# A change to a kernel

A Trainium2 kernel in raw Bass. Each change is traced through the code before it is run; then its result is given, and at the end why.

## The inputs

From the reference program:

~~~python
kernel_name = 'mk_macaron_d1_jaxref_r8_57b42b'
~~~

The reference program's inputs, by name, type and shape:

~~~text
L0_attn_x: float32 [32, 256, 128]
L0_attn_W_qk: float32 [128, 256]
L0_attn_b_qk: float32 [256]
L0_attn_W_v: float32 [128, 256]
L0_attn_b_v: float32 [256]
L0_attn_W_g: float32 [128, 256]
L0_attn_b_g: float32 [256]
L0_attn_W_o: float32 [256, 128]
L0_attn_b_o: float32 [128]
L0_ffn_Wfc_s: float32 [128, 512]
L0_ffn_bfc_s: float32 [512]
L0_ffn_Wproj_s: float32 [512, 128]
L0_ffn_bproj_s: float32 [128]
L0_ffn_Wr: float32 [128, 8]
L0_ffn_Wfc: float32 [8, 128, 512]
L0_ffn_bfc: float32 [8, 512]
L0_ffn_Wproj: float32 [8, 512, 128]
L0_ffn_bproj: float32 [8, 128]
~~~

## The kernel

This version passes the check below. Parts that the changes do not touch are left out, as marked.

~~~python
import math
from contextlib import ExitStack
import numpy as np
import concourse.bass as bass
from concourse import mybir
F32 = mybir.dt.float32
F32R = mybir.dt.float32r
U32 = mybir.dt.uint32
I32 = mybir.dt.int32
ALU = mybir.AluOpType
ACT = mybir.ActivationFunctionType
AX = mybir.AxisListType
ds = bass.ds
P = 128
SEQ = 256
TB = SEQ // P
HEADS, KD, VD = 16, 8, 16
VB = HEADS * VD
HID = 512
NE = 8
EX = NE + 1
JOB = 512
SUB = JOB // P
CH = HID // P
TOKENS = 32 * SEQ
SEQS = TOKENS // SEQ
BLOCKS = TOKENS // P
HALF = BLOCKS // 2
TILES = TOKENS // JOB
GRAIN = JOB // 2
MOST = TOKENS // 2 // GRAIN
PAIR_JOBS = NE // 2
HALF_JOBS = -(-(TOKENS // GRAIN + NE - 1) // 2)
ENTRIES = HALF_JOBS + PAIR_JOBS
JOBS = 2 * HALF_JOBS
LN_EPS = 1e-5
RMS_EPS = float(np.finfo(np.float32).eps)
DENOM_LO, DENOM_HI = 1.0, 50000.0
UP_RING, G_RING = 3, 8
PAIRS = HEADS // 2
QUADS, A_RING = HEADS // 4, 2
# ... lines 42 to 47 stand in the diff
CAUSAL = 3 * P
ROW = 2 * HID
C_ID, C_BEFORE, C_IOTA = 0, P, 2 * P
C_LOWER = C_IOTA + NE
C_FULL = C_LOWER + NE * NE
C_EVEN = C_FULL + MOST
C_ENTRY = C_EVEN + PAIR_JOBS
C_END = C_ENTRY + 2 * ENTRIES
def job_order():
    shared = [("shared", t) for t in range(TILES)]
    pairs, whole = ([[("routed", HALF_JOBS * half + k) for k in ks] for half in range(2)]
                    for ks in (range(PAIR_JOBS), range(PAIR_JOBS, HALF_JOBS)))
    routed_order = []
    for half in range(2):
        for i, pair in enumerate(pairs[half]):
            routed_order += [pair] + whole[half][3 * i:3 * i + 3]
        routed_order += whole[half][3 * PAIR_JOBS:]
    assert sorted(routed_order) == sorted(pairs[0] + whole[0] + pairs[1] + whole[1])
    jobs, routed_before, shared_before, sets_before = [], 0, 0, 0
    for layer in range(2):
        order = shared[:SHARED_FIRST[layer]] + routed_order + shared[SHARED_FIRST[layer]:]
        for at, (kind, k) in enumerate(order):
            routed = kind == "routed"
            pair = routed and k % HALF_JOBS < PAIR_JOBS
            sets = range(sets_before, sets_before + (2 if pair else 1 if routed else 0))
            entry = ENTRIES * (k // HALF_JOBS) + (2 * (k % HALF_JOBS) if pair else k % HALF_JOBS + PAIR_JOBS)
            jobs.append({"n": len(jobs), "layer": layer, "routed": routed, "k": k, "half": k // HALF_JOBS if routed else None,
                         "first": at == 0, "last": at == len(order) - 1, "ordinal": routed_before if routed else shared_before,
                         "pair": pair, "sets": sets, "entry": entry})
            routed_before += routed
            shared_before += not routed
            sets_before += len(sets)
    return jobs
def set_users(jobs):
    return {s: (job, i) for job in jobs for i, s in enumerate(job["sets"])}
def down_schedule(jobs):
    users, slots, last = set_users(jobs), {}, -1
    for s, (job, i) in sorted(users.items()):
        free = users[s - 2][0]["n"] + 2 if s >= 2 else 0
        at = min(max(job["n"], free, last + (i > 0)), job["n"] + 1)
        assert at >= free
        slots.setdefault(at, []).append(s)
        last = at
    return slots
def ffn_programs(nc, m):
    sb, pb, sem = m["placed"]("ffn", m["region"]), m["bank"], m["sem"]
    jobs = job_order()
    of_layer = [[job for job in jobs if job["layer"] == layer] for layer in range(2)]
    routed_jobs = [job for job in jobs if job["routed"]]
    users, down_slots = set_users(jobs), down_schedule(jobs)
    x, w_hi, w_lo, ident = m["x"], m["w_hi"], m["w_lo"], m["ident"][:]
    slot, gate, ring, wr, biases = m["slot"], m["gate"], m["ring"], m["wr"], m["biases"]
    eps, half_neg, euler, egap = m["eps"], m["half_neg"], m["euler"], m["egap"]
    xn = sb("xn", [P, BLOCKS, P])
    again = m["placed"]("ffn_again", m["region"])
    w_up = [again("w_up2", [P, 2, HID], F32R)]
    w_down = [sb("w_down0", [P, 2, HID], F32R), again("w_down1", [P, 2, HID], F32R)]
    w_up = [sb(f"w_up{i}", [P, 2, HID], F32R) for i in range(2)] + w_up
    big_even = m["placed"]("ffn_big", m["region"] + 4 * (BLOCKS * P + 6 * HID))("big0", [P, 3 * JOB])
    h = [sb(f"h{i}", [P, 2 * JOB]) for i in range(4)]
    const, ones = sb("const", [P, C_END]), sb("ones", [P, P])
    before = const[:, C_BEFORE:C_BEFORE + P]
    xf = [sb(f"xf{i}", [P, JOB]) for i in range(2)]
    xj = [sb(f"xj{i}", [P, SUB, P]) for i in range(2)]
    stats = [sb(f"stats{i}", [P, SUB, 6]) for i in range(2)]
    mv = [sb(f"mv{i}", [P, SUB, 2]) for i in range(2)]
    veps, rstd = sb("veps", [P, SUB]), [sb(f"rstd{i}", [P, SUB]) for i in range(2)]
    mv1, veps1, rstd1, shifted = sb("mv1", [P, HALF, 2]), *(sb(n, [P, HALF]) for n in ("veps1", "rstd1", "shifted"))
    logits = sb("logits", [P, HALF, NE])
    gap, egap1 = sb("gap", [P, BLOCKS]), sb("egap1", [P, BLOCKS])
    best = [sb(f"best{i}", [P, HALF]) for i in range(2)]
    number, total, counts = sb("number", [P, HALF]), sb("total", [P, NE]), sb("counts", [P, NE])
    parts_of, start, end = (sb(n, [P, 2, NE]) for n in ("parts_of", "start", "end"))
    first_slot, whole_slots, shift = (sb(n, [P, NE]) for n in ("first_slot", "whole_slots", "shift"))
    pairs, above = sb("pairs", [P, 2, NE, NE]), sb("above", [P, PAIR_JOBS])
    pad, over, slot_f = sb("pad", [P, 1]), sb("over", [P, ENTRIES]), sb("slot_f", [P, BLOCKS])
    expert, table = sb("expert", [P, ENTRIES]), sb("table", [P, 2 * ENTRIES], I32)
    x_hi, x_lo = sb("x_hi", [P, JOB], F32R), sb("x_lo", [P, JOB], F32R)
    h_hi = [sb(f"h_hi{i}", [P, 2 * JOB], F32R) for i in range(2)]
    h_lo = [sb(f"h_lo{i}", [P, 2 * JOB], F32R) for i in range(2)]
    bias_up = [sb(f"bias_up{i}", [P, CH]) for i in range(UP_SETS)]
    bias_down = [sb(f"bias_down{i}", [P, 1]) for i in range(2)]
    y_sb, y_rows = xf[0], sb("y_rows", [P, SUB, P])
    staging = m["placed"]("ffn_stage", m["region"] + 4 * BLOCKS * P)
    stage = [staging(f"stage{i}", [P, ROW])[:] for i in range(STAGES)]
    up_ps = [pb(i) for i in range(UP_RING)]
    y_ps, t_ps, b_ps = pb(3), pb(4), pb(5)
    turn_ps, r_ps = pb(6), pb(7)
    logits_ps, counts_ps, total_ps = r_ps[:, 0:HALF * NE], r_ps[0:BLOCKS, HALF * NE:HALF * NE + NE], r_ps[:, HALF * NE + NE:HALF * NE + 2 * NE]
    loaded_x = [sem(f"loaded_x{i}") for i in range(3)]
    loaded_small, loaded_const = sem("loaded_small"), sem("loaded_const")
    loaded_w = [sem(f"loaded_w{i}") for i in range(STAGES)]
    w_hi_done, w_lo_done = sem("w_hi_done"), sem("w_lo_done")
    cleared, stored, preset = [sem(f"cleared{i}") for i in range(2)], sem("stored"), sem("preset")
    var_eps1, rstd1_done, shift_done = sem("var_eps1"), sem("rstd1_done"), sem("shift_done")
    stats_step, var_eps, rstd_done, xn_done = sem("stats_step"), sem("var_eps"), sem("rstd_done"), sem("xn_done")
    xn_turned, xf_done, logits_done = sem("xn_turned"), sem("xf_done"), sem("logits_done")
    route, gap_done, egap_done, gate_step = sem("route"), sem("gap_done"), sem("egap_done"), sem("gate_step")
    counted, placed, totalled = sem("counted"), sem("placed"), sem("totalled")
    table_done, slots_done = sem("table_done"), sem("slots_done")
    x_loaded = [sem(f"x_loaded{i}") for i in range(2)]
    x_turned, x_hi_done, x_lo_done = sem("x_turned"), sem("x_hi_done"), sem("x_lo_done")
    m["x_turned"] = x_turned
    up_ready, down_ready = [sem(f"up_ready{i}") for i in range(UP_SETS)], sem("down_ready")
    up_done, gelu_done, hi_done, lo_done = sem("up_done"), sem("gelu_done"), sem("hi_done"), sem("lo_done")
    down_half, y_taken, y_turned = sem("down_half"), sem("y_taken"), sem("y_turned")
    rows_done, y_stored, x_updated = sem("rows_done"), m["y_stored"], sem("x_updated")
    scattered, gathered, combined = [sem(f"scattered{i}") for i in range(2)], m["gathered"], sem("combined")
    STATS = 2 * SUB
    counted_here = {"updates": 0, "combined": 0}
    def rows_of(dram, job):
        at = SUB * (job["k"] % HALF_JOBS)
        return dram[job["half"]][:, at:at + SUB, :]
    def up_weights_at(s):
        return 48 * (s // UP_SETS + 1)
    def norms_over(layer):
        return {"scattered": 16 * BLOCKS * (layer + 1), "turned": JOBS * layer + TILES * layer + HALF_TILES}
    def gathers(layer, half):
        first = BLOCKS * (2 * layer + half)
        return range(first, first + BLOCKS)
    def block_and_choice(k):
        return k // BLOCKS % 2 * HALF + k % BLOCKS // 2, k % 2
    def sync_const(sp):
        sp.dma_start(const[:], m["const_dram"]).then_inc(loaded_const, 16)
    def sync_load(sp):
        sp.dma_start(x[:, 0:2 * SUB, :], m["x_dram"][:, 0:2 * SUB, :]).then_inc(loaded_x[0], 16)
        sp.dma_start(ident, m["ident_dram"]).then_inc(loaded_small, 16)
        sync_const(sp)
        for dst, src in ((wr[:], m["wr_dram"]), (biases[:], m["bias_dram"])):
            sp.dma_start(dst, src).then_inc(loaded_small, 16)
        sp.dma_start(x[:, 2 * SUB:HALF, :], m["x_dram"][:, 2 * SUB:HALF, :]).then_inc(loaded_x[1], 16)
        sync_weights(sp, 0)
        sp.dma_start(x[:, HALF:, :], m["x_dram"][:, HALF:, :]).then_inc(loaded_x[2], 16)
        sync_clear(sp, 0)
        for e in range(1, STAGES):
            sync_weights(sp, e)
        sync_clear(sp, 1)
        for e in range(STAGES, EX):
            sync_weights(sp, e)
        sp.wait_ge(w_lo_done, EX)
    def sync_weights(sp, e):
        if e >= STAGES:
            sp.wait_ge(w_lo_done, e - STAGES + 1)
        up, down = m["w_dram"][e]
        sp.dma_start(stage[e % STAGES][:, 0:HID], up).then_inc(loaded_w[e % STAGES], 16)
        sp.dma_start(stage[e % STAGES][:, HID:].rearrange("p (c n) -> p c n", c=CH), down).then_inc(loaded_w[e % STAGES], 16)
    def sync_clear(sp, half):
        if half == 0:
            sp.wait_ge(preset, 2)
        for t in range(HALF_JOBS):
            sp.dma_start(m["x_slots"][half][:, SUB * t:SUB * (t + 1), :], y_rows[:]).then_inc(cleared[half], 16)
    def load_job(sp, job):
        ordinal = job["ordinal"]
        if ordinal >= 2:
            sp.wait_ge(x_turned, routed_jobs[ordinal - 2]["n"] + 1)
        sp.wait_ge(scattered[job["half"]], 16 * BLOCKS * (job["layer"] + 1))
        sp.dma_start(xj[ordinal % 2][:], rows_of(m["x_slots"], job)).then_inc(x_loaded[ordinal % 2], 16)
    def place_up(sp, job):
        sp.wait_ge(table_done, 2 * job["layer"] + job["half"] + 1)
        for at, s in enumerate(job["sets"]):
            e = sp.value_load(table[0:1, job["entry"] + at:job["entry"] + at + 1], min_val=1, max_val=NE)
            if s >= UP_SETS:
                sp.wait_ge(gelu_done, CH * (users[s - UP_SETS][0]["n"] + 1))
            if s % UP_SETS == 2:
                sp.wait_ge(scattered[0], norms_over(job["layer"])["scattered"])
                sp.wait_ge(x_turned, norms_over(job["layer"])["turned"])
            for i, part in enumerate((w_hi, w_lo)):
                sp.dma_start(w_up[s % UP_SETS][:, i, :].bitcast(F32), part[:, ds(e, 1), 0:HID].squeeze(1).bitcast(F32))\
                  .then_inc(up_ready[s % UP_SETS], 16)
            sp.dma_start(bias_up[s % UP_SETS][:], biases[:, ds(e, 1), 0:CH].squeeze(1)).then_inc(up_ready[s % UP_SETS], 16)
    def sync_jobs(sp, layer):
        for job in of_layer[layer]:
            if job["routed"]:
                load_job(sp, job)
                place_up(sp, job)
    def sync_store(sp, half):
        for t in range(half * TILES // 2, (half + 1) * TILES // 2):
            sp.wait_ge(combined, gathers(1, half)[0] + 2 * SUB * (t - half * TILES // 2 + 1))
            sp.wait_ge(x_updated, TILES + t + 1)
            sp.dma_start(m["out_dram"][:, SUB * t:SUB * (t + 1), :], x[:, SUB * t:SUB * (t + 1), :]).then_inc(stored, 16)
    def sync_end(sp):
        sp.wait_ge(stored, 16 * TILES)
        for half in range(2):
            sp.wait_ge(cleared[half], 16 * HALF_JOBS)
        sp.wait_ge(y_stored, 16 * 2 * JOBS)
    def turn_rows(pe, layer, t):
        at = TILES * layer + t
        pe.wait_ge(xn_done, SUB * (at + 1))
        in_head = t < HALF_TILES
        back = 2 if in_head else 1
        if at >= back:
            pe.wait_ge(xf_done, at - back + 1)
        if t == HALF_TILES:
            pe.wait_ge(slots_done, 2 * layer + 1)
        bank = t_ps if in_head and t % 2 == 0 else turn_ps
        for j in range(SUB):
            last = pe.transpose(bank[:, j * P:(j + 1) * P], xn[:, SUB * t + j, :], ident)
        last.then_inc(xn_turned, 1)
    def score_rows(pe, layer, t):
        pe.wait_ge(xf_done, TILES * layer + t + 1)
        if t == HALF_TILES:
            pe.wait_ge(route, PLACE * 2 * layer + ROUTE + 3)
        for j in range(SUB):
            cols = slice((SUB * (t % HALF_TILES) + j) * NE, (SUB * (t % HALF_TILES) + j + 1) * NE)
            last = pe.matmul(logits_ps[:, cols], xf[t % 2 if t < HALF_TILES else 1][:, j * P:(j + 1) * P], wr[:], start=True, stop=True)
        last.then_inc(logits_done, 1)
    def count_rows(pe, q):
        chosen = chosen_of(q)
        pe.wait_ge(loaded_const, 16 * (q // 2 + 1))
        pe.wait_ge(route, PLACE * q + ROUTE)
        for e in range(NE):
            last = pe.matmul(counts_ps[:, e:e + 1], chosen[:, e, :], ones[:, 0:1], start=True, stop=True)
        last.then_inc(counted, 1)
    def place_rows(pe, q):
        chosen, ahead = chosen_of(q), ahead_of(q)
        pe.wait_ge(route, PLACE * q + ROUTE + 2)
        pe.matmul(total_ps, ones[0:BLOCKS, :], counts[0:BLOCKS, :], start=True, stop=True).then_inc(totalled, 1)
        pe.matmul(turn_ps, before, chosen.rearrange("p e c -> p (e c)"), start=True, stop=False)
        pe.matmul(turn_ps, ones[0:BLOCKS, :], ahead.rearrange("p e c -> p (e c)"), start=False, stop=True).then_inc(placed, 1)
    def tensor_route(pe, layer):
        if layer == 0:
            pe.wait_ge(loaded_small, 48)
        for t in range(HALF_TILES):
            turn_rows(pe, layer, t)
            if t:
                score_rows(pe, layer, t - 1)
        score_rows(pe, layer, HALF_TILES - 1)
        count_rows(pe, 2 * layer)
        place_rows(pe, 2 * layer)
    def tensor_between(pe, layer, i):
        t = HALF_TILES + i - TURN_AT
        if HALF_TILES <= t - 1 < TILES:
            score_rows(pe, layer, t - 1)
        if HALF_TILES <= t < TILES:
# ... lines 282 to 288 left out
    def tensor_jobs(pe, layer):
        def turn(job):
            if job["routed"]:
                pe.wait_ge(x_loaded[job["ordinal"] % 2], 16 * (job["ordinal"] // 2 + 1))
            else:
                pe.wait_ge(xn_done, SUB * (TILES * layer + job["k"] + 1))
# ... lines 295 to 297 left out
            last.then_inc(x_turned, 1)
# ... lines 299 to 345 left out
            pe.wait_ge(w_lo_done, 1)
        turn(mine[0])
        for i, job in enumerate(mine):
            up(job)
            if i + 1 < len(mine):
                turn(mine[i + 1])
            if i >= 2:
                back(mine[i - 2])
            if i >= 1:
                down(mine[i - 1])
            tensor_between(pe, layer, i)
        back(mine[-2])
        down(mine[-1])
        back(mine[-1])
    def take_turned(act, layer, t):
        at = TILES * layer + t
        act.wait_ge(xn_turned, at + 1)
        in_head = t < HALF_TILES
        back = 2 if in_head else 1
        if at >= back:
            act.wait_ge(logits_done, at - back + 1)
        act.activation(xf[t % 2 if in_head else 1][:], t_ps if in_head and t % 2 == 0 else turn_ps, ACT.Copy).then_inc(xf_done, 1)
    def round_weights(act, e):
        act.wait_ge(loaded_w[e % STAGES], 32 * (e // STAGES + 1))
        act.activation(w_hi[:, e, :], stage[e % STAGES], ACT.Copy).then_inc(w_hi_done, 1)
    def scalar_route(act, layer):
        if layer == 0:
            act.wait_ge(loaded_small, 48)
        for t in range(HALF_TILES):
            take_turned(act, layer, t)
            if layer == 0 and t == 3:
                round_weights(act, 0)
    def scalar_between(act, layer, i):
        t = HALF_TILES + i
        if t < TILES:
            act.wait_ge(shift_done, layer + 1)
            for j in range(SUB):
                n = SUB * t + j
                act.activation(xn[:, n, :], x[:, n, :], ACT.Identity, bias=shifted[:, n - HALF:n - HALF + 1],
                               scale=rstd1[:, n - HALF:n - HALF + 1]).then_inc(xn_done, 1)
        t = HALF_TILES + i - TURN_AT - 1
        if HALF_TILES <= t < TILES:
            take_turned(act, layer, t)
        if layer == 0 and 1 <= i - SPLIT_AT < EX:
            round_weights(act, i - SPLIT_AT)
    def scalar_jobs(act, layer):
        def take_x(job):
            n = job["n"]
            act.wait_ge(x_turned, n + 1)
            if n:
                act.wait_ge(up_done, CH * n)
            act.activation(x_hi[:], t_ps, ACT.Copy).then_inc(x_hi_done, 1)
        def place_down(s):
            job, at = users[s]
            act.wait_ge(table_done, 2 * layer + job["half"] + 1)
            if layer == 0:
                act.wait_ge(w_lo_done, EX)
            if s % 2:
                act.wait_ge(scattered[0], norms_over(layer)["scattered"])
                act.wait_ge(x_turned, norms_over(layer)["turned"])
            e = act.value_load(table[0:1, job["entry"] + at:job["entry"] + at + 1], min_val=1, max_val=NE)
            if s >= 2:
                act.wait_ge(y_taken, users[s - 2][0]["n"] + 1)
            for i, part in enumerate((w_hi, w_lo)):
                act.activation(w_down[s % 2][:, i, :], part[:, ds(e, 1), HID:].squeeze(1), ACT.Copy)
            act.activation(bias_down[s % 2][:], biases[:, ds(e, 1), CH:CH + 1].squeeze(1), ACT.Copy).then_inc(down_ready, 1)
        def hidden(job):
            n = job["n"]
            bias = [bias_up[s % UP_SETS][:] for s in job["sets"]] or [biases[:, 0, 0:CH]]
            for c in range(CH):
                if c % 2 == 0 and n >= 2:
                    act.wait_ge(lo_done, 2 * n - 3 + c // 2)
                act.wait_ge(up_done, CH * n + c + 1)
                to = h[2 * (n % 2) + c // 2][:, (c % 2) * JOB:(c % 2 + 1) * JOB]
                for cols, added in zip(shares(job), bias):
                    last = act.activation(to[:, cols], up_ps[c % UP_RING][:, cols], ACT.Gelu_apprx_tanh, bias=added[:, c:c + 1])
                last.then_inc(gelu_done, 1)
                if c == 1:
                    for s in down_slots.get(n, ()):
                        if users[s][0]["layer"] == layer:
                            place_down(s)
        def take_y(job):
            n = job["n"]
            act.wait_ge(down_half, 2 * n + 2)
            if job["routed"]:
                act.wait_ge(down_ready, job["sets"][-1] + 1)
            if not job["first"]:
                act.wait_ge(y_turned, n)
            bias = [bias_down[s % 2][:] for s in job["sets"]] or [biases[:, 0, CH:CH + 1]]
            for cols, added in zip(shares(job), bias):
                last = act.activation(y_sb[:, cols], y_ps[:, cols], ACT.Identity, bias=added)
            last.then_inc(y_taken, 1)
        def take_rows(job):
            act.wait_ge(y_turned, job["n"] + 1)
            if job["ordinal"]:
                act.wait_ge(y_stored, 16 * job["ordinal"])
            else:
                for half in range(2):
                    act.wait_ge(cleared[half], 16 * HALF_JOBS)
            act.activation(y_rows[:].rearrange("p j c -> p (j c)"), b_ps, ACT.Copy).then_inc(rows_done, 1)
            act.wait_ge(rows_done, job["ordinal"] + 1)
            act.dma_start(rows_of(m["y_slots"], job), y_rows[:]).then_inc(y_stored, 16)
        mine = of_layer[layer]
        take_x(mine[0])
        for i, job in enumerate(mine):
            if i >= 2:
                take_y(mine[i - 2])
            hidden(job)
            if i + 1 < len(mine):
                take_x(mine[i + 1])
            if i >= 2 and mine[i - 2]["routed"]:
                take_rows(mine[i - 2])
            scalar_between(act, layer, i)
        take_y(mine[-2])
        for s in down_slots.get(mine[-1]["n"] + 1, ()):
            if users[s][0]["layer"] == layer:
                place_down(s)
        if mine[-2]["routed"]:
# ... lines 464 to 480 left out
    def ahead_of(q):
        return third(q, 1)[0:BLOCKS, :].rearrange("p (e c) -> p e c", e=NE)
    def row_stats(dve, layer, t):
        at, scaled = TILES * layer + t, HALF_TILES * layer + t
        if layer == 0:
            dve.wait_ge(loaded_x[0 if t < 2 else 1 if t < HALF_TILES else 2], 16)
        if t < HALF_TILES and scaled >= 2:
# ... lines 488 to 491 left out
        for j in range(SUB):
            to = mv[t % 2][:, j, :] if t < HALF_TILES else mv1[:, SUB * (t - HALF_TILES) + j, :]
# ... lines 494 to 497 left out
    def vector_between(dve, layer, i, routing):
        if layer == 0 and 2 <= i - SPLIT_AT < EX + 1:
            split_weights(dve, i - SPLIT_AT - 1)
        for _ in range(ROUTING_STEPS.get(i, 0)):
            next(routing, None)
    def choose_and_place(dve, q):
        layer, half = q // 2, q % 2
# ... lines 505 to 513 left out
        if half:
            if layer:
                dve.wait_ge(combined, gathers(layer, 0)[0])
# ... lines 517 to 520 left out
        dve.wait_ge(logits_done, TILES * layer + HALF_TILES * (half + 1))
# ... lines 522 to 548 left out
        dve.tensor_copy(counts[0:BLOCKS, :], counts_ps).then_inc(route, 1)
        spread = [BLOCKS, NE, BLOCKS]
        dve.tensor_tensor(ahead, counts_ps.unsqueeze(2).to_broadcast(spread), before[0:BLOCKS, 0:BLOCKS].unsqueeze(1).to_broadcast(spread),
# ... lines 552 to 622 left out
        by_column = [P, NE, BLOCKS]
# ... lines 624 to 641 left out
        dve.tensor_copy(slot[:, half * BLOCKS:(half + 1) * BLOCKS], slot_f[:]).then_inc(slots_done, 1)
    def vector_route(dve, layer):
        for t in range(HALF_TILES):
# ... lines 645 to 649 left out
        normalise(dve, layer, HALF_TILES - 1)
        middle = HALF_TILES + 6
        for t in range(HALF_TILES, middle):
            row_stats(dve, layer, t)
        for step, _ in enumerate(choose_and_place(dve, 2 * layer)):
            if step == ROUTE:
                for t in range(middle, TILES):
# ... lines 657 to 659 left out
    def normalise(dve, layer, t):
        dve.wait_ge(rstd_done, HALF_TILES * layer + t + 1)
# ... lines 662 to 673 left out
    def combine(dve, k):
        n, choice = block_and_choice(k)
        dve.wait_ge(gathered[k % G_RING], 16 * (k // G_RING + 1))
        dve.wait_ge(x_updated, counted_here["updates"])
        if choice:
            dve.wait_ge(combined, k)
        dve.scalar_tensor_tensor(x[:, n, :], ring[:, k % G_RING, :], gate[:, choice, n:n + 1], x[:, n, :],
                                 ALU.mult, ALU.add).then_inc(combined, 1)
        counted_here["combined"] = k + 1
    def vector_jobs(dve, layer, meanwhile):
# ... lines 684 to 691 left out
            if n:
                dve.wait_ge(down_half, 2 * n - 1 + s)
            dve.tensor_copy(h_hi[s][:], buf[:]).then_inc(hi_done, 1)
            dve.wait_ge(hi_done, 2 * n + s + 1)
            dve.tensor_tensor(h_lo[s][:], buf[:], h_hi[s][:].bitcast(F32), ALU.subtract).then_inc(lo_done, 1)
        def update(job):
            t = job["k"]
            dve.wait_ge(y_turned, job["n"] + 1)
            if counted_here["combined"]:
                dve.wait_ge(combined, counted_here["combined"])
            rows = x[:, SUB * t:SUB * (t + 1), :].rearrange("p j c -> p (j c)")
            dve.scalar_tensor_tensor(rows, b_ps, 0.5, rows, ALU.mult, ALU.add).then_inc(x_updated, 1)
            counted_here["updates"] += 1
        mine, routing = of_layer[layer], choose_and_place(dve, 2 * layer + 1)
        split_x(mine[0])
        for i, job in enumerate(mine):
            if i + 1 < len(mine):
                split_x(mine[i + 1])
            if i >= 2 and not mine[i - 2]["routed"]:
                update(mine[i - 2])
            split_h(job, 0)
            split_h(job, 1)
            vector_between(dve, layer, i, routing)
            meanwhile(i)
        for job in mine[-2:]:
            if not job["routed"]:
                update(job)
    def row_scale(pool, layer, t):
        at, scaled = TILES * layer + t, HALF_TILES * layer + t
        pool.wait_ge(stats_step, STATS * (at + 1))
        if scaled:
            pool.wait_ge(rstd_done, scaled)
        pool.tensor_tensor(veps[:], mv[t % 2][:, :, 1], eps[:], ALU.add).then_inc(var_eps, 1)
        pool.wait_ge(var_eps, scaled + 1)
        if at >= 2:
            pool.wait_ge(xn_done, SUB * (at - 1))
        pool.tensor_tensor(rstd[t % 2][:], veps[:], half_neg[:], ALU.pow).then_inc(rstd_done, 1)
    def pool_route(pool, layer):
        if layer == 0:
            pool.wait_ge(preset, 1)
        for t in range(HALF_TILES):
            row_scale(pool, layer, t)
        pool.wait_ge(stats_step, STATS * TILES * (layer + 1))
        if layer:
            pool.wait_ge(xn_done, SUB * TILES * layer)
        pool.tensor_tensor(veps1[:], mv1[:, :, 1], eps[:, 0:1].to_broadcast([P, HALF]), ALU.add).then_inc(var_eps1, 1)
        pool.wait_ge(var_eps1, layer + 1)
        pool.tensor_tensor(rstd1[:], veps1[:], half_neg[:, 0:1].to_broadcast([P, HALF]), ALU.pow).then_inc(rstd1_done, 1)
    def slots_of(half, k):
        col = half * BLOCKS + (k % 2) * HALF + k // 2
        return bass.IndirectOffsetOnAxis(ap=slot[:, col:col + 1], axis=0)
    def pool_scatter(pool, q):
        layer, half = q // 2, q % 2
        pool.wait_ge(slots_done, q + 1)
        pool.wait_ge(xn_done, SUB * (TILES * layer + HALF_TILES * (half + 1)))
# ... lines 747 to 752 stand in the diff
        pool.wait_ge(gap_done, q + 1)
        pool.tensor_tensor(egap[:, rows], euler[:, rows], gap[:, rows], ALU.pow).then_inc(egap_done, 1)
    def pool_gather(pool, k):
        layer, half = k // (2 * BLOCKS), k // BLOCKS % 2
        pool.wait_ge(y_stored, 16 * (JOBS * layer + HALF_JOBS * (half + 1)))
        if k >= G_RING:
            pool.wait_ge(combined, k - G_RING + 1)
        pool.indirect_dma_start(ring[:, k % G_RING, :], None, m["y_slot_rows"][half], slots_of(half, k % BLOCKS))\
            .then_inc(gathered[k % G_RING], 16)
    return {"sync_const": sync_const, "sync_load": sync_load, "sync_jobs": sync_jobs, "sync_store": sync_store, "sync_end": sync_end,
            "tensor_route": tensor_route, "tensor_jobs": tensor_jobs, "scalar_route": scalar_route, "scalar_jobs": scalar_jobs,
            "vector_preset": vector_preset, "vector_route": vector_route, "vector_gates": vector_gates, "combine": combine,
            "vector_jobs": vector_jobs, "pool_route": pool_route, "pool_scatter": pool_scatter, "pool_gather": pool_gather,
            "gathers": gathers}
def retention_programs(nc, m):
    sb, pb = m["placed"]("ret", m["region"]), m["bank"]
    def sem(n):
        return m["sem"]("ret_" + n)
    seqs = SEQS
    x, ident = m["x"], m["ident"][:]
    parts = sb("parts", [P, 2, 2, SEQ], F32R)
    x_hi = [sb(f"x_hi{i}", [P, SEQ], F32R) for i in range(2)]
    x_lo = [sb(f"x_lo{i}", [P, SEQ], F32R) for i in range(2)]
    v = [sb(f"v{i}", [P, TB, PAIRS, 3, VD]) for i in range(2)]
    r_turned = sb("r_turned", [P, TB * VB])
    mask = sb("mask", [P, 2 * P])
    decay = sb("decay", [P, 2, SEQ])
    wqk_hi = sb("wqk_hi", [P, 2 * P], F32R)
    wqk_lo = sb("wqk_lo", [P, 2 * P], F32R)
    wvg_hi = sb("wvg_hi", [P, 2 * VB], F32R)
    wvg_lo = sb("wvg_lo", [P, 2 * VB], F32R)
    wo = sb("wo", [P, VB // P, P])
    bvg = sb("bvg", [P, 2 * VB])
    bo = sb("bo", [P, P])
    f = sb("f", [P, 2, SEQ])
    sums = sb("sums", [P, SEQ])
    bqk = sb("bqk", [P, 2])
    pick = sb("pick", [P, 32 + QUADS - 1])
    eps = sb("eps", [P, TB])
    half_neg = sb("half_neg", [P, TB])
    power = sb("power", [P, TB * HEADS])
    w_qk, w_vg = sums, f[:].rearrange("p k t -> p (k t)")
    xn = sb("xn", [P, TB, P])
    carrier = sb("carrier", [P, 1])
    stats = sb("stats", [P, TB, 6])
    mv = sb("mv", [P, TB, 2])
    veps = sb("veps", [P, TB])
    rstd = sb("rstd", [P, TB])
    qk = [sb(f"qk{i}", [P, QUADS, 2, SEQ], F32R) for i in range(2)]
    gates = [sb(f"gates{i}", [P, TB, VB]) for i in range(3)]
    masked = [sb(f"masked{i}", [P, 4, CAUSAL]) for i in range(QUADS)]
    absed = [sb(f"absed{i}", [P, 4, CAUSAL]) for i in range(A_RING)]
    r_sb = [sb(f"r_sb{i}", [P, TB * VB]) for i in range(2)]
    square = sb("square", [P, TB * VB])
    denom = sb("denom", [P, TB * HEADS])
    ssum = sb("ssum", [P, TB * HEADS])
    gated_t = square
# ... lines 810 to 812 left out
    loaded = sem("loaded")
    split_hi, split_lo, preset = sem("split_hi"), sem("split_lo"), sem("preset")
    stats_step, var_eps, rstd_done, xn_done = sem("stats_step"), sem("var_eps"), sem("rstd_done"), sem("xn_done")
    bias_added = sem("bias_added")
    xn_turned, x_hi_done, x_lo_done = sem("xn_turned"), sem("x_hi_done"), sem("x_lo_done")
    qk_projected, v_projected, g_projected = sem("qk_projected"), sem("v_projected"), sem("g_projected")
    f_done, hi_done, lo_done = sem("f_done"), sem("hi_done"), sem("lo_done")
    qk_spread, qk_loaded = sem("qk_spread"), sem("qk_loaded")
    v_done, g_done = sem("v_done"), sem("g_done")
    scored, mask_done, off_done, mixed = sem("scored"), sem("mask_done"), sem("off_done"), sem("mixed")
    abs_done, summed = sem("abs_done"), sem("summed")
    sums_taken, sums_turned = sem("sums_taken"), sem("sums_turned")
    r_evicted, r_back, r_taken, square_done = sem("r_evicted"), sem("r_back"), sem("r_taken"), sem("square_done")
    norm_step, root_done, r_gated, norm_applied = sem("norm_step"), sem("root_done"), sem("r_gated"), sem("norm_applied")
    gated_turned, gated_t_done, out_done, x_updated = sem("gated_turned"), sem("gated_t_done"), sem("out_done"), sem("x_updated")
    jobs_over = 16 * JOBS
# ... lines 829 to 835 left out
    def sync_load(sp):
        sp.wait_ge(m["x_turned"], TILES + JOBS)
# ... lines 838 to 842 left out
    def sync(sp):
        def spread(b, par):
            sp.wait_ge(lo_done, b + 1)
            if not first(b):
                sp.wait_ge(qk_loaded, 16 * b)
            for copy in range(4):
                src = parts[:].bitcast(F32).rearrange("p k h t -> p (k h) t")
                of_q, of_k = copy // 2, 2 + copy % 2
                sp.dma_start(m["qk_copies"][:, copy], src[:, of_q:of_k + 1:of_k - of_q, :]).then_inc(qk_spread, 16)
            sp.wait_ge(qk_spread, 64 * (b + 1))
            if after(b, 1):
                sp.wait_ge(scored, QUADS * (b - 1))
            sp.dma_start(qk[par][:].bitcast(F32).rearrange("p g k t -> p g (k t)"), m["qk_rows"]).then_inc(qk_loaded, 16)
        for b in range(seqs):
            spread(b, b % 2)
# ... lines 858 to 1309 left out
def build(nc, x, const, mask, decay, w_qk, b_qk, w_vg, b_vg, w_o, b_o, wfc_s, wproj_s, wr, wfc, wproj, biases,
          x_slots, y_slots, qk_copies, out):
    ctx = ExitStack()
    with ctx:
        def sb(n, shape, dt=F32):
            return ctx.enter_context(nc.sbuf_tensor(n, shape, dt))
        def sem(n):
            return ctx.enter_context(nc.semaphore(n))
# ... lines 1318 to 1320 left out
        def placed(prefix, start):
            at = [start]
            def allocate(n, shape, dt=F32):
                t = nc.alloc_sbuf_tensor_at(f"{prefix}_{n}", shape, dt, offset=at[0])
# ... lines 1325 to 1328 left out
        m = {
            "sem": sem, "bank": bank, "placed": placed,
            "y_stored": sem("y_stored"), "gathered": [sem(f"gathered{i}") for i in range(G_RING)],
            "x": sb("x", [P, BLOCKS, P]),
            "w_hi": sb("w_hi", [P, EX, ROW], F32R), "w_lo": sb("w_lo", [P, EX, ROW], F32R),
            "ident": sb("ident", [P, P]), "wr": sb("wr", [P, NE]), "biases": sb("biases", [P, EX, CH + 1]),
            "slot": sb("slot", [P, 2 * BLOCKS], U32), "gate": sb("gate", [P, 2, BLOCKS]), "ring": sb("ring", [P, G_RING, P]),
            "eps": sb("eps", [P, SUB]), "half_neg": sb("half_neg", [P, SUB]), "euler": sb("euler", [P, BLOCKS]),
            "egap": sb("egap", [P, BLOCKS]),
# ... lines 1338 to 1340 left out
                      + [(wfc[e], wproj[e].rearrange("(c p) n -> p c n", p=P)) for e in range(NE)],
            "x_slot_rows": x_slots, "x_slots": [a.rearrange("(n p) c -> p n c", p=P) for a in x_slots],
            "y_slot_rows": y_slots, "y_slots": [a.rearrange("(n p) c -> p n c", p=P) for a in y_slots],
            "mask_dram": mask, "decay_dram": decay,
            "qk_copies": qk_copies.rearrange("(r c) (k t) -> r c k t", c=4, k=2), "qk_rows": qk_copies.rearrange("(g p) n -> p g n", p=P),
            "w_qk_dram": w_qk, "b_qk_dram": b_qk, "w_vg_dram": w_vg, "b_vg_dram": b_vg,
            "w_o_dram": w_o.rearrange("(k p) n -> p k n", p=P), "b_o_dram": b_o,
        }
        m["region"] = nc.sbuf_base
        ffn, ret = ffn_programs(nc, m), retention_programs(nc, m)
        gathers, block = ffn["gathers"], ctx.enter_context(nc.Block())
        def spread(ks, i, start, each):
            return ks[max(0, (i - start) * each):max(0, (i - start + 1) * each)]
        @block.sync
        def _(sp):
            ffn["sync_load"](sp)
            ffn["sync_jobs"](sp, 0)
            ret["sync_load"](sp)
            ret["sync"](sp)
            sp.wait_ge(ret["x_updated"], SEQS)
            ffn["sync_const"](sp)
            ffn["sync_jobs"](sp, 1)
            ffn["sync_store"](sp, 0)
            ffn["sync_store"](sp, 1)
            ffn["sync_end"](sp)
        @block.tensor
        def _(pe):
            ffn["tensor_route"](pe, 0)
            ffn["tensor_jobs"](pe, 0)
            ret["tensor"](pe)
            ffn["tensor_route"](pe, 1)
            ffn["tensor_jobs"](pe, 1)
        @block.scalar
        def _(act):
            ffn["scalar_route"](act, 0)
            ffn["scalar_jobs"](act, 0)
            ret["scalar_prepare"](act)
            ret["scalar"](act)
            ffn["scalar_route"](act, 1)
            ffn["scalar_jobs"](act, 1)
        @block.vector
        def _(dve):
            def in_jobs(layer):
                first_gather = TILES + HALF_JOBS + 4
                last_gather = TILES + JOBS + 3
                def meanwhile(i):
                    i += TILES - SHARED_FIRST[layer]
                    if i == first_gather:
                        ffn["vector_gates"](dve, 2 * layer)
                        ffn["vector_gates"](dve, 2 * layer + 1)
                    for k in spread(gathers(layer, 0), i, first_gather, 4):
                        ffn["combine"](dve, k)
                    if layer == 1:
                        for k in spread(gathers(1, 1), i, last_gather, 5):
                            ffn["combine"](dve, k)
# ... lines 1396 to 1403 stand in the diff
            ffn["vector_jobs"](dve, 0, in_jobs(0))
            ret["vector_prepare"](dve)
            ret["vector"](dve, in_retention)
            ffn["vector_route"](dve, 1)
            ffn["vector_jobs"](dve, 1, in_jobs(1))
            for k in remaining:
                ffn["combine"](dve, k)
# ... lines 1411 to 1417 stand in the diff
            ffn["pool_scatter"](pool, 1)
            for k in gathers(0, 0):
                ffn["pool_gather"](pool, k)
            for k in gathers(0, 1)[:4]:
                ffn["pool_gather"](pool, k)
            ret["gpsimd"](pool, in_retention)
            ffn["pool_route"](pool, 1)
            ffn["pool_scatter"](pool, 2)
            ffn["pool_scatter"](pool, 3)
            for half in range(2):
                for k in gathers(1, half):
                    ffn["pool_gather"](pool, k)
def causal_mask():
    tri = np.triu(np.ones((P, P)))
    return np.concatenate([tri, tri], axis=1).astype(np.float32)
def decay_factors():
    gamma = (1.0 - 2.0 ** (-5.0 - np.arange(HEADS)))[:, None]
    at = np.arange(SEQ)[None, :]
    scale = np.sqrt((1.0 - gamma ** (at + 1)) / (1.0 - gamma))
    both = np.stack([gamma ** (at - P) / scale, gamma ** (P - at)], axis=1)
    return np.repeat(both, KD, axis=0).reshape(P, 2 * SEQ).astype(np.float32)
def constants():
    c = np.zeros((P, C_END), np.float32)
    c[:, C_ID:C_ID + P] = np.eye(P)
    c[:, C_BEFORE:C_BEFORE + P] = np.triu(np.ones((P, P)), 1)
    c[:, C_IOTA:C_IOTA + NE] = np.arange(NE) - NE
    c[:, C_LOWER:C_LOWER + NE * NE] = np.tril(np.ones((NE, NE)), -1).reshape(-1)
    c[:, C_FULL:C_FULL + MOST] = GRAIN * np.arange(MOST)
    c[:, C_EVEN:C_EVEN + PAIR_JOBS] = 2 * np.arange(PAIR_JOBS)
    grains = np.arange(2 * PAIR_JOBS)
    entry = np.full((ENTRIES, 2), 1e6)
    entry[:2 * PAIR_JOBS, 0] = grains
    entry[:, 1] = np.concatenate([grains // 2, np.arange(PAIR_JOBS, HALF_JOBS)])
    c[:, C_ENTRY:C_ENTRY + 2 * ENTRIES] = entry.reshape(-1)
    return c
def kernel(L0_attn_x, L0_attn_W_qk, L0_attn_b_qk, L0_attn_W_v, L0_attn_b_v, L0_attn_W_g, L0_attn_b_g,
           L0_attn_W_o, L0_attn_b_o, L0_ffn_Wfc_s, L0_ffn_bfc_s, L0_ffn_Wproj_s, L0_ffn_bproj_s, L0_ffn_Wr,
           L0_ffn_Wfc, L0_ffn_bfc, L0_ffn_Wproj, L0_ffn_bproj):
    import concourse.bacc as bacc
    from concourse.bass_utils import run_bass_kernel_spmd
    shape = np.shape(L0_attn_x)
    arrays = {
        "x": np.reshape(L0_attn_x, (-1, P)),
        "const": constants(),
        "mask": causal_mask(),
        "decay": decay_factors(),
        "w_qk": L0_attn_W_qk,
        "b_qk": np.reshape(L0_attn_b_qk, (2, P)).T,
        "w_vg": np.concatenate([L0_attn_W_v, L0_attn_W_g], axis=1),
        "b_vg": np.concatenate([L0_attn_b_v, L0_attn_b_g]),
        "w_o": L0_attn_W_o,
        "b_o": L0_attn_b_o,
        "wfc_s": L0_ffn_Wfc_s,
        "wproj_s": L0_ffn_Wproj_s,
        "wr": L0_ffn_Wr,
        "wfc": L0_ffn_Wfc,
# ... lines 1474 to 1491 left out
~~~

## The check

Each version is built for the chip and then run in the instruction-level simulator with its race detector on. The run must end, and the outputs must be finite and agree with the reference within bounds. A version can fail by a data race, a semaphore race, a deadlock, NaN or inf, wrong values, a read of memory that it has not written, or a refusal by the build. The simulator fills memory that was never written with NaN and refuses most reads of bytes that still belong to an earlier tile.

## Change 1, to the kernel above

~~~diff
--- before.py
+++ after.py
@@ -42,6 +42,7 @@
 ROUTE, PLACE = 12, 42
 HALF_TILES = TILES // 2
 UP_SETS, STAGES = 3, 3
+IN_FLIGHT = 4
 TURN_AT, SPLIT_AT, COUNT_AT, PLACE_AT = 1, 1, 12, 14
 ROUTING_STEPS = {10: 6, 11: 8, 13: 1, 15: 12, 16: 12, 17: 12}
 SHARED_FIRST = (16, 13)
@@ -747,6 +748,8 @@
         if layer == 0:
             pool.wait_ge(cleared[half], 16 * HALF_JOBS)
         for k in range(BLOCKS):
+            if k >= IN_FLIGHT:
+                pool.wait_ge(scattered[half], 16 * (BLOCKS * layer + k - IN_FLIGHT + 1))
             pool.indirect_dma_start(m["x_slot_rows"][half], slots_of(half, k), xn[:, half * HALF + k // 2, :], None)\
                 .then_inc(scattered[half], 16)
         rows = slice(half * HALF, (half + 1) * HALF)
@@ -1396,8 +1399,9 @@
                             remaining.remove(k)
                 return meanwhile
             def in_retention(b, p):
-                for k in spread(gathers(0, 1), 2 * b + p - 1, 0, 2) if p in (1, 2) else ():
-                    ffn["combine"](dve, k)
+                if p in (1, 3, 5):
+                    for k in gathers(0, 1)[3 * b + p // 2:3 * b + p // 2 + 1]:
+                        ffn["combine"](dve, k)
             remaining = list(gathers(1, 1))
             ffn["vector_preset"](dve)
             ffn["vector_route"](dve, 0)
@@ -1411,7 +1415,7 @@
         @block.gpsimd
         def _(pool):
             def in_retention(b, place):
-                for k in gathers(0, 1)[4 * (b + 1) + place:4 * (b + 1) + (4 if place == 2 else place + 1)]:
+                for k in gathers(0, 1)[3 * b + 4 + place:3 * b + 5 + place]:
                     ffn["pool_gather"](pool, k)
             ffn["pool_route"](pool, 0)
             ffn["pool_scatter"](pool, 0)
~~~

### Trace

1. The hunks, in order.
   - `IN_FLIGHT = 4` is a new constant.
   - `pool_scatter` gains, for `k >= 4`, a Pool wait on `scattered[half]` before each indirect DMA.
   - The Vector `in_retention` now combines one gather at each of p = 1, 3, 5 in place of two at each of p = 1, 2; this touches `ring`, `x`, `gate`, `combined`.
   - The Pool `in_retention` now gathers index `3b+4+place`, one per place, in place of four per b.

2. Constants: TOKENS = 8192, BLOCKS = 64, HALF = 32, SEQS = 32, G_RING = 8. `gathers(0, 1)` is 64..127, 64 entries. A tile of the scatter is `xn[:, half * HALF + k // 2, :]`, 128 partitions by 128 columns, one DMA adding 16 to `scattered[half]`.

3. Scatter by hand, layer 0, half 0. k = 0..3 issue without a wait, so up to 64 can arrive. At k = 4 the wait is `16 * (0 + 4 - 4 + 1)` = 16. At k = 5 it is 32 with 80 issued. At k = 63 it is 16·60 = 960 with 63·16 = 1008 issued. Layer 1: at k = 4 it is 16·65 = 1040 with 1024 left from layer 0 and 64 newly issued. Every threshold can be reached by what has been issued, so the Pool cannot hang on itself here.

4. Which increments meet the wait at k = 4? Four DMAs are in flight on one semaphore, and the wait asks for 16 of a possible 64. The Trainium skill's DMA page says each DMA's increment is made up of +1s from engines that finish independently, and that with two DMAs in flight on one semaphore a wait for an earlier one's total can be filled by a later one's early completions. It asks for one semaphore per in-flight slot. Being all on the Pool queue does not help, since that page orders no completions across the 16 engines.

5. Does another line order the four? Between the DMAs of k = 0..3 there is no wait; `slots_done`, `xn_done` and `cleared` precede the loop. Nothing closes it. The value 16 can come from any mixture of DMAs 0 to 3, and the value 960 from any mixture among the last four.

6. Does the old code wait on a partial count like that? The printed waits on `scattered` are `16 * BLOCKS * (job["layer"] + 1)` = 1024 or 2048, the full total of a pass. Before layer 1's scatter, `load_job` has waited for layer 0's total. `gathered` has one semaphore per ring slot, `loaded_x` has three for three loads, `loaded_w` one per stage. `y_stored` counts up, but `take_rows` waits for `16 * job["ordinal"]` before the next store, so one is in flight. The added wait is the only printed one that DMAs in flight together can meet in more than one way.

7. Does the ambiguity harm data? The scatter writes distinct slots and the wait guards no reuse; `xn` stays in place and consumers wait for the full total. Values should therefore hold. The fault is in the meaning of the semaphore wait, not in bytes.

8. Gathers by hand. Indices 0..3 are issued beforehand. b = 0 issues 4, 5, 6; b = 1 issues 7, 8, 9; b = 19 issues 61, 62, 63; later slices are empty. Old `place == 2` shows places 0, 1, 2. No index is skipped.

9. Combines: b = 0 does 0, 1, 2; b = 1 does 3, 4, 5; b = 21 does 63. `3 * b + p // 2` for p = 1, 3, 5 gives 3b, 3b+1, 3b+2. Combine 3b+2 needs the gather issued at b−1, place 1. Gather 3b+6 waits `combined` at 3b+63, met by index 3b−1 at the end of b−1. The ring does not lock. The callers of both hooks are left out, so whether p reaches 5 is not printed; PAIRS = 8 would suit it.

10. Are the rows of `x` finished before retention uses them? Sequence b takes blocks 2b, 2b+1; from b = 16 these need indices up to 4b−61. At b = 20 that is 19, while 3·20 = 60 are combined already. Even two sequences ahead, 27 is covered. The exact cross-engine waits are left out.

11. Weighing: the partial wait on `scattered[half]` is met in the first scatter, before any routed jobs or retention, and stands on every schedule since four DMAs may always be pending. The hook spacing is only a possible later fault. The forecast is a semaphore race at `pool.wait_ge(scattered[half], ...)` for k = 4.

Verdict before the run: it fails with a semaphore race (chance of passing: 17 in 100).

### Result

The version failed with a semaphore race.

~~~text
SemaphoreRace: Pool (I-27208) waits for semaphore $160 scattered0 >= 16, which can be met by Pool (I-27196) (incremented it to 16) and also by Pool (I-27205) (incremented it to 64): on hardware the wait may pass after either.
~~~

## Trying a fix

Steps 4 and 5 found it: `scattered0 >= 16` is the k = 4 wait, I-27196 the k = 0 scatter and I-27205 the k = 3 scatter, bringing 64. Each wait must count every scatter issued, so draining full groups of `IN_FLIGHT` keeps the bound and the totals consumers expect.

~~~diff
--- before.py
+++ after.py
@@ -749,6 +749,6 @@
             pool.wait_ge(cleared[half], 16 * HALF_JOBS)
         for k in range(BLOCKS):
-            if k >= IN_FLIGHT:
-                pool.wait_ge(scattered[half], 16 * (BLOCKS * layer + k - IN_FLIGHT + 1))
+            if k and k % IN_FLIGHT == 0:
+                pool.wait_ge(scattered[half], 16 * (BLOCKS * layer + k))
             pool.indirect_dma_start(m["x_slot_rows"][half], slots_of(half, k), xn[:, half * HALF + k // 2, :], None)\
                 .then_inc(scattered[half], 16)
~~~

At k = 4 the wait becomes 64, exactly what has been issued, and at k = 60 it is 960; layer 1 starts from 1024. Uncounted increments belong to scatters issued after the wait, so they cannot meet it, and at most four are pending. Final totals stay 1024 and 2048. The remaining risk is the new retention spacing, which this failure may have hidden; its callers are left out, but the printed ring arithmetic leaves slack. A pass is likely. Chance of passing: 85 in 100.

The patched version passed the check.

The pass confirms for the simulator, not run on a chip, that draining removes the ambiguity. The cause's "Each wait must count every scatter issued" is too strong: one semaphore per in-flight slot would also serve. The patch orders more than needed. At k = 4, 8, ... it waits for all four scatters, giving up the overlap of a scatter with the three before it across group edges. No run tested the hook hunks alone.

## Why change 1 failed

The deciding rule is the Trainium skill's DMA page: engines finish independently, so a later DMA's increments can fill an earlier one's count. A wait that counts everything issued so far escapes this, because later increments are ordered after it. Before the change these lines issued the same DMAs unthrottled, and the printed consumers waited for a pass's full total.

On a chip the wait would not hold the in-flight limit it states. By the printed code it protects no bytes: slots are distinct and consumers wait for the full total. So only the checker objects; not run on a chip.

The trace in hindsight. The forecast was right. Step 4 decided it, with step 5 confirming that no line orders the four DMAs.

Step 5 is false in "the value 960 from any mixture among the last four": 1008 issued less 960 leaves 48 missing, and those increments need not belong to the last four DMAs, since earlier waits were equally ambiguous.

Step 9 is false in "met by index 3b−1 at the end of b−1": `combined` at 3b+63 means index 3b−2, combined at p = 3 of b−1.

The later hook spacing raised in steps 9 and 11 rested on callers left out; the patched version keeps those hooks and passed, which settles it for the simulator.

To carry over. When a wait is added between DMAs that share one semaphore, compare its threshold with the total already issued on it; if the threshold is smaller, and the DMAs it leaves out were not issued after the counted ones had completed, several in-flight DMAs can meet it. Then let the wait count everything issued, or give each slot its own semaphore.
